# A change to a kernel

A Trainium2 kernel in Tile. Each change is traced through the code before it is run; then its result is given, and at the end why.

## The inputs

From the reference program:

~~~python
kernel_name = 'mk_adj_resnorm_d2_adj_512_022de6'
def setup_inputs(seed: int = 0):
    np.random.seed(seed)
    _w = jnp.asarray
    def _rec_inputs():
        import jax
        import jax.numpy as jnp
        _gk = jax.random.key(seed)
        x = -0.0002928 + 1 * jax.random.normal(jax.random.fold_in(_gk, 1), (32, 512, 512), jnp.float32)
        _w = (1.0 + jnp.arange(512, dtype=jnp.float32)) ** -0.5
        _w = _w / _w.mean()
        _pij = jnp.clip(0.03125 * _w[:, None] * _w[None, :], 0.0, 1.0)
        _a = jax.random.uniform(jax.random.fold_in(_gk, 2), (512, 512)) < _pij
        _a = jnp.logical_or(_a, jnp.eye(512, dtype=bool))
        _af = _a.astype(jnp.float32)
        adj = _af
        return x, adj
    x, adj = _rec_inputs()
    def _L0_gnn_setup():
        import jax, jax.numpy as jnp
        import numpy as np
        B, N, D = (4, 2048, 512)
        H, HD = (8, 64)
        key = jax.random.key(seed)
        ks = jax.random.split(key, 6)
        x = jax.random.normal(ks[0], (B, N, D), dtype=jnp.float32)
        adj = (jax.random.uniform(ks[1], (N, N)) < 0.1).astype(jnp.float32)
        adj = jnp.maximum(adj, jnp.eye(N, dtype=jnp.float32))
        s = 0.02
        Wq = jax.random.normal(ks[2], (D, H * HD), dtype=jnp.float32) * s
        Wk = jax.random.normal(ks[3], (D, H * HD), dtype=jnp.float32) * s
        Wv = jax.random.normal(ks[4], (D, H * HD), dtype=jnp.float32) * s
        bq = jnp.zeros((H * HD,), dtype=jnp.float32)
        bk = jnp.zeros((H * HD,), dtype=jnp.float32)
        bv = jnp.zeros((H * HD,), dtype=jnp.float32)
        return {'x': x, 'adj': adj, 'Wq': Wq, 'bq': bq, 'Wk': Wk, 'bk': bk, 'Wv': Wv, 'bv': bv}
    _L0_gnn_all = _L0_gnn_setup()
    _L0_gnn_in = {k: v for k, v in _L0_gnn_all.items() if k in ('Wq', 'bq', 'Wk', 'bk', 'Wv', 'bv', )}
    del _L0_gnn_all
    def _L1_gnn_setup():
        import jax, jax.numpy as jnp
        import numpy as np
        B, N, F_IN, F_OUT = (16, 2048, 512, 512)
        key = jax.random.key(seed)
        k1, k2, k3 = jax.random.split(key, 3)
        x = jax.random.normal(k1, (B, N, F_IN), dtype=jnp.float32)
        adj = jax.random.uniform(k2, (N, N), dtype=jnp.float32)
        bound = np.sqrt(6.0 / F_OUT)
        weight = jax.random.uniform(k3, (F_IN, F_OUT), dtype=jnp.float32, minval=-bound, maxval=bound)
        bias = jnp.zeros((F_OUT,), dtype=jnp.float32)
        return {'x': x, 'adj': adj, 'weight': weight, 'bias': bias}
    _L1_gnn_all = _L1_gnn_setup()
    _L1_gnn_in = {k: v for k, v in _L1_gnn_all.items() if k in ('weight', 'bias', )}
    del _L1_gnn_all
    return {
        "x": x,
        "adj": adj,
        "L0_gnn_Wq": _L0_gnn_in["Wq"],
        "L0_gnn_bq": _L0_gnn_in["bq"],
        "L0_gnn_Wk": _L0_gnn_in["Wk"],
        "L0_gnn_bk": _L0_gnn_in["bk"],
        "L0_gnn_Wv": _L0_gnn_in["Wv"],
        "L0_gnn_bv": _L0_gnn_in["bv"],
        "L1_gnn_weight": _L1_gnn_in["weight"],
        "L1_gnn_bias": _L1_gnn_in["bias"],
    }
~~~

## The kernel

This version passes the check below.

~~~python
from contextlib import ExitStack
import concourse.bass as bass
import concourse.tile as tile
from concourse import mybir
from concourse.bass import ts
from concourse.masks import make_identity
from concourse._compat import with_exitstack
F32 = mybir.dt.float32
I32 = mybir.dt.int32
BF16 = mybir.dt.bfloat16
F32R = mybir.dt.float32r
AF = mybir.ActivationFunctionType
ALU = mybir.AluOpType
AX = mybir.AxisListType
P = 128
H = 8
HD = 64
EPS = 1e-5
MASKED = -1e9
TINY = 1.1754943508222875e-38
CUT = 60.0
INV_LOW, INV_HIGH = 1e-25, 1e25
class InOrder:
    def __init__(self, tc, engine):
        self.tc, self.engine = tc, engine
    def __getattr__(self, name):
        op = getattr(self.engine, name)
        def pinned(*args, **kwargs):
            return self.tc.keep_in_program_order(op(*args, **kwargs))
        return pinned
@with_exitstack
def unshifted(
    ctx: ExitStack,
    tc: tile.TileContext,
    x: bass.AP,
    adj: bass.AP,
    Wq: bass.AP,
    bq: bass.AP,
    Wk: bass.AP,
    bk: bass.AP,
    Wv: bass.AP,
    bv: bass.AP,
    W1: bass.AP,
    b1: bass.AP,
    out: bass.AP,
):
    nc = tc.nc
    B, N, D = x.shape
    NT = N // P
    DT = D // P
    G = H // 2
    SCALE = 1.0 / HD**0.5
    tensor, vector, scalar, gpsimd = (InOrder(tc, e) for e in (nc.tensor, nc.vector, nc.scalar, nc.gpsimd))
    consts = ctx.enter_context(tc.tile_pool(name="consts", bufs=1))
    acts = ctx.enter_context(tc.tile_pool(name="acts", bufs=2))
    work = ctx.enter_context(tc.tile_pool(name="work", bufs=2))
    small = ctx.enter_context(tc.tile_pool(name="small", bufs=3))
    ps_mm = ctx.enter_context(tc.tile_pool(name="ps_mm", bufs=3, space=bass.MemoryType.PSUM))
    ps_sc = ctx.enter_context(tc.tile_pool(name="ps_sc", bufs=2, space=bass.MemoryType.PSUM))
    ps_av = ctx.enter_context(tc.tile_pool(name="ps_av", bufs=1, space=bass.MemoryType.PSUM))
    HALF = N // 2
    X, XT = {}, {}
    def load_x(b, j):
        if b == 0 and j == 1:
            X[b, j] = work.tile([P, 8, DT, 32], F32, name="x1", tag="e", bufs=4)
        else:
            X[b, j] = acts.tile([P, 8, DT, 32], F32, name="x", bufs=1)
        for q in range(4):
            nc.sync.dma_start(
                X[b, j][32 * q : 32 * (q + 1)],
                x[b, ts(j, HALF), ts(q, P)].rearrange("(k s) (t r) -> s k t r", s=32, r=32),
            )
    def turn(b, j):
        if j == 0:
            XT[b] = acts.tile([P, 7, 2, HALF], F32, name="xT", bufs=1)
        vector.transpose(
            XT[b][:, 2 * j : 2 * j + 2].rearrange("p i u (k s) -> p (i u) k s", s=32),
            X.pop((b, j)).rearrange("p k t r -> p t k r"),
        )
        if j == 0 and b:
            load_x(b, 1)
    def combine(b, at):
        t = XT[b]
        to, a, c = ((4, 2, 0), (5, 3, 4), (6, 3, 2), (2, 5, 1))[at]
        engine = gpsimd if b else vector
        engine.tensor_tensor(t[:, to], t[:, a], t[:, c], ALU.subtract)
    R = {}
    def load_residual(b, i):
        R[b, i] = work.tile([P, D], F32, name="xr", tag="ob", bufs=4)
        nc.sync.dma_start(R[b, i], x[b, ts(i, P), :])
    def load_parts(w, name, engine):
        t = consts.tile([P, 7, 2, HALF], F32, name=name)
        for i in range(2):
            for q in range(4):
                engine.dma_start(
                    t[32 * q : 32 * (q + 1), 2 * i : 2 * i + 2].rearrange("r j u o -> r (j u) o"),
                    w[ts(q, P), ts(i, HALF)].rearrange("(t r) o -> r t o", r=32),
                )
        return t
    def weigh(t, engine):
        engine.tensor_tensor(t[:, 4], t[:, 2], t[:, 3], ALU.add)
        engine.tensor_tensor(t[:, 5], t[:, 4], t[:, 0], ALU.subtract)
        engine.tensor_tensor(t[:, 6], t[:, 0], t[:, 2], ALU.subtract)
        engine.tensor_tensor(t[:, 2], t[:, 1], t[:, 5], ALU.subtract)
    def load_weight(w, name, pool=consts):
        t = pool.tile([P, DT, w.shape[1]], F32, name=name)
        nc.sync.dma_start(t, w.rearrange("(t p) o -> p t o", p=P))
        return t
    def load_row(v, name, engine):
        t = consts.tile([P, v.shape[0]], F32, name=name)
        engine.dma_start(t, bass.AP(tensor=v.tensor, offset=v.offset, ap=[[0, P], [1, v.shape[0]]]))
        return t
    def load_column(v, name):
        t = consts.tile([P, DT], F32, name=name)
        nc.sync.dma_start(t, v.rearrange("(t p) -> p t", p=P))
        return t
    load_x(0, 0)
    load_x(0, 1)
    wv = load_parts(Wv, "wv", nc.scalar)
    bv_r = load_row(bv, "bv_r", nc.scalar)
    bk_c = load_column(bk, "bk_c")
    bq_c = load_column(bq, "bq_c")
    wk = load_parts(Wk, "wk", nc.sync)
    wq = load_parts(Wq, "wq", nc.sync)
    adj_sb = acts.tile([P, NT, N], F32, name="yT")
    nc.sync.dma_start(adj_sb, adj.rearrange("(t p) o -> p t o", p=P))
    w1 = load_weight(W1, "w1")
    b1_r = load_row(b1, "b1_r", nc.sync)
    ident = consts.tile([P, P], F32, name="ident")
    make_identity(nc, ident)
    minus_half = consts.tile([P, NT], F32, name="minus_half")
    gpsimd.memset(minus_half, -0.5)
    sel = consts.tile([P, 2, 32], F32, name="sel")
    gpsimd.memset(sel, 0.0)
    for c in range(2):
        gpsimd.memset(sel[:, c, c : c + 1], 1.0)
    FINE = consts.tile([P, B], F32, name="fine")
    maskT = consts.tile([P, NT, N], BF16, name="maskT")
    adjT = consts.tile([P, NT, N], F32R, name="adjT")
    dis = consts.tile([P, NT], F32, name="dis")
    lost = consts.tile([P, NT], F32, name="lost")
    def adjacency(m):
        p = ps_mm.tile([P, N], F32, name="mm")
        for n in range(NT):
            tensor.transpose(p[:, ts(n, P)], adj_sb[:, n, ts(m, P)], ident)
        vector.tensor_scalar(maskT[:, m, :], p, 0.0, MASKED, op0=ALU.is_equal, op1=ALU.mult)
        vector.tensor_copy(adjT[:, m, :], p)
        off = work.tile([P, N], F32, name="off", tag="e", bufs=4)
        vector.tensor_tensor(off, p, adjT[:, m, :], ALU.not_equal)
        vector.tensor_reduce(lost[:, m : m + 1], off, AX.X, ALU.add)
    def degrees():
        deg = consts.tile([P, NT], F32, name="deg")
        vector.tensor_reduce(deg, adj_sb, AX.X, ALU.add)
        pos = consts.tile([P, NT], F32, name="pos")
        vector.tensor_scalar(pos, deg, 0.0, None, op0=ALU.is_gt)
        safe = consts.tile([P, NT], F32, name="safe")
        vector.tensor_scalar(safe, deg, TINY, None, op0=ALU.max)
        root = consts.tile([P, NT], F32, name="root")
        gpsimd.tensor_tensor(root, safe, minus_half, ALU.pow)
        vector.tensor_mul(dis, root, pos)
    KQ, V = {}, {}
    bias = consts.tile([P, 2, DT], F32, name="bias")
    step = consts.tile([P, 2, 2], F32, name="step")
    def biases():
        vector.tensor_copy(bias[:, 0], bk_c)
        vector.tensor_scalar(bias[:, 1], bq_c, SCALE, None, op0=ALU.mult)
        vector.tensor_sub(step, bias[:, :, 2:], bias[:, :, :2])
    def value_biases():
        vector.tensor_sub(bv_r[:, HALF:], bv_r[:, HALF:], bv_r[:, :HALF])
    def seven(multiply, first, middle, out):
        t = {}
        def piece(k, i, j):
            p = ps_mm.tile([P, 2, HALF], F32, name="mm")
            multiply(p, i, j)
            if k == 0:
                t["e1"] = work.tile([P, 2, HALF], F32, name="e1", bufs=1)
                first(t["e1"], p)
            elif k == 1:
                vector.tensor_add(out(0, 0), t["e1"], p)
            elif k == 2:
                t["u1"] = t["e1"]
                vector.tensor_add(t["u1"], t["e1"], p)
            elif k == 3:
                t["u2"] = work.tile([P, 2, HALF], F32, name="u2", bufs=1)
                middle(t["u2"], t["u1"], p)
            elif k == 4:
                vector.tensor_add(out(1, 1), t["u2"], p)
                vector.tensor_add(t["u1"], t["u1"], p)
            elif k == 5:
                vector.tensor_sub(out(1, 0), t["u2"], p)
            elif k == 6:
                vector.tensor_add(out(0, 1), t["u1"], p)
        order = [(0, 0), (1, 1), (5, 5), (6, 6), (4, 4), (3, 2), (2, 3)]
        return [(2.1, piece, (k, *args)) for k, args in enumerate(order)]
    def values_of(b):
        def multiply(p, i, j):
            for r in range(2):
                for u in range(2):
                    tensor.matmul(
                        p[:, r, :], XT[b][:, j, u, ts(r, P)], wv[:, i, u, :],
                        start=u == 0, stop=u == 1,
                    )
        def first(e1, p):
            V[b] = acts.tile([P, NT, D], F32, name="v")
            vector.tensor_add(e1, p, bv_r[:, None, :HALF].to_broadcast([P, 2, HALF]))
        def middle(u2, u1, p):
            vector.tensor_add(u2, u1, p)
            vector.tensor_add(u2, u2, bv_r[:, None, HALF:].to_broadcast([P, 2, HALF]))
        def out(i, j):
            return V[b][:, 2 * j : 2 * j + 2, ts(i, HALF)]
        return seven(multiply, first, middle, out)
    def keys_and_queries(b, r):
        def multiply(p, i, j):
            for c, w in enumerate((wk, wq)):
                for u in range(2):
                    tensor.matmul(
                        p[:, c, :], w[:, i, u, ts(r, P)], XT[b][:, j, u, :],
                        start=u == 0, stop=u == 1,
                    )
        def first(e1, p):
            for g in (r, r + 2):
                KQ[b, g] = acts.tile([P, 2, N], F32, name="kq", bufs=5)
            for c in range(2):
                scalar.activation(e1[:, c], p[:, c], AF.Identity, bias=bias[:, c, r : r + 1], scale=1.0)
        def middle(u2, u1, p):
            for c in range(2):
                vector.scalar_tensor_tensor(
                    u2[:, c], u1[:, c], step[:, c, r : r + 1], p[:, c], op0=ALU.add, op1=ALU.add
                )
        def out(i, j):
            return KQ[b, r + 2 * i][:, :, ts(j, HALF)]
        return seven(multiply, first, middle, out)
    def turns(b):
        return [(0, turn, (b, 0))], [(0, turn, (b, 1))] + [(0, combine, (b, k)) for k in range(4)]
    E, ACC, AV, SM, YT, HI, LO = {}, {}, {}, {}, {}, {}, {}
    def scores(s):
        b, g, jj = s
        E[s] = [work.tile([P, 2, N], F32, name="e", bufs=4) for _ in range(2)]
        for l in range(2):
            j = 2 * jj + l
            e = E[s][l]
            p = ps_sc.tile([P, 2, N], F32, name="sc")
            for k in range(2):
                r = slice(k * HD, (k + 1) * HD)
                tensor.matmul(p[:, k, :], KQ[b, g][r, 0, ts(j, P)], KQ[b, g][r, 1, :], start=True, stop=True)
            vector.scalar_tensor_tensor(
                e, p, CUT, maskT[:, j, None, :].to_broadcast([P, 2, N]), op0=ALU.min, op1=ALU.add
            )
            scalar.activation(e, e, AF.Exp)
        if jj == 0:
            ACC[b, g] = work.tile([P, 2, N], F32, name="acc", bufs=3)
            gpsimd.tensor_add(ACC[b, g], E[s][0], E[s][1])
        else:
            for l in range(2):
                gpsimd.tensor_add(ACC[b, g], ACC[b, g], E[s][l])
    def values(s):
        b, g, jj = s
        e = E.pop(s)
        if jj == 0:
            AV[b, g] = ps_av.tile([P, N], F32, name="av")
        av = AV[b, g]
        for l in range(2):
            j = 2 * jj + l
            for k in range(2):
                tensor.matmul(
                    av[k * HD : (k + 1) * HD, :], V[b][:, j, ts(2 * g + k, HD)], e[l][:, k, :],
                    start=j == 0, stop=j == NT - 1,
                )
        if jj == 0:
            return
        yb = work.tile([P, 4, NT, 32], F32, name="yb", bufs=1)
        vector.transpose(
            yb.rearrange("p l i s -> p i l s"), av.rearrange("p (i r l) -> p i l r", i=NT, l=4)
        )
        if g == ORDER[0]:
            YT[b] = acts.tile([P, NT, D], F32, name="yT")
        for q in range(4):
            nc.sync.dma_start(
                YT[b][:, :, (4 * g + q) * 32 : (4 * g + q + 1) * 32],
                yb[32 * q : 32 * (q + 1)],
            )
    def sums(b, c):
        p = ps_mm.tile([P, N], F32, name="mm")
        for q in range(4):
            tensor.matmul(
                p[32 * q : 32 * (q + 1), :], sel[:, c, :], ACC[b, ORDER[2 * c + q // 2]][:, q % 2, :],
                start=True, stop=True,
            )
        if c == 0:
            SM[b] = work.tile([P, N], F32, name="sT", bufs=1)
            scalar.copy(SM[b], p)
        else:
            vector.scalar_tensor_tensor(SM[b], p, 1e-36, SM[b], op0=ALU.max, op1=ALU.add)
    def statistics(y, mv, ve):
        st = small.tile([P, 6], F32, name="st")
        vector.bn_stats(st, y)
        vector.bn_aggr(mv, st)
        vector.tensor_scalar(ve, mv[:, 1:2], EPS, None, op0=ALU.add)
    def inverse_root(ve):
        rstd = small.tile([P, ve.shape[1]], F32, name="rstd")
        gpsimd.tensor_tensor(rstd, ve, minus_half[:, : ve.shape[1]], ALU.pow)
        return rstd
    def finish(b):
        t = {}
        def inverse():
            sT = SM.pop(b)
            p = ps_mm.tile([P, NT, 2, 2, 32], F32, name="mm")
            for i in range(NT):
                tensor.transpose(p[:, i].rearrange("p a k r -> p (a k r)"), sT[:, ts(i, P)], ident)
            t["inv"] = small.tile([P, NT, H], F32, name="inv")
            inv = t["inv"].rearrange("p i (a c k) -> p i a c k", a=2, c=2)
            for c in range(2):
                vector.reciprocal(inv[:, :, :, c], p[:, :, :, :, c])
        def judge():
            inv = t["inv"].rearrange("p i h -> p (i h)")
            low = small.tile([P, NT * H], F32, name="low")
            vector.tensor_scalar(low, inv, INV_LOW, None, op0=ALU.is_gt)
            vector.scalar_tensor_tensor(low, inv, INV_HIGH, low, op0=ALU.is_lt, op1=ALU.mult)
            vector.tensor_reduce(FINE[:, b : b + 1], low, AX.X, ALU.add)
        def add(i):
            y = YT[b][:, i, :]
            vector.tensor_mul(
                y.rearrange("p (h d) -> p h d", h=H), y.rearrange("p (h d) -> p h d", h=H),
                t["inv"][:, i, :, None].to_broadcast([P, H, HD]),
            )
            gpsimd.tensor_add(y, y, R.pop((b, i)))
        def measure(i):
            if i == 0:
                t["mv"] = small.tile([P, NT, 2], F32, name="mv1")
                t["ve"] = small.tile([P, NT], F32, name="ve1")
            statistics(YT[b][:, i, :], t["mv"][:, i, :], t["ve"][:, i : i + 1])
        def root():
            t["rstd"] = inverse_root(t["ve"])
        def norm(i):
            if i == 0:
                HI[b] = acts.tile([P, NT, D], F32R, name="hi", bufs=1)
                LO[b] = acts.tile([P, NT, D], F32R, name="lo", bufs=1)
            x1 = YT[b][:, i, :]
            vector.tensor_scalar(
                x1, x1, t["mv"][:, i, 0:1], t["rstd"][:, i : i + 1], op0=ALU.subtract, op1=ALU.mult
            )
            scalar.activation(HI[b][:, i, :], x1, AF.Copy, scale=dis[:, i : i + 1])
        def split(i):
            x1 = YT[b][:, i, :]
            vector.scalar_tensor_tensor(
                LO[b][:, i, :], x1, dis[:, i : i + 1], HI[b][:, i, :], op0=ALU.mult, op1=ALU.subtract
            )
            gpsimd.tensor_add(x1, x1, b1_r)
        order = [(0.6, inverse, ())] + [(0, add, (i,)) for i in range(NT)] + [(0, measure, (i,)) for i in range(NT)]
        order += [(0, root, ()), (0, judge, ()), (0, norm, (0,)), (0, norm, (1,)), (0, split, (0,)), (0, norm, (2,))]
        order += [(0, split, (1,)), (0, norm, (3,)), (0, split, (2,)), (0, split, (3,))]
        return order
    def weave(side, main):
        out, done = [], 0
        for k, piece in enumerate(main):
            due = len(side) * (k + 1) // len(main)
            out += side[done:due] + [piece]
            done = due
        return out + side[done:]
    def convolve(b):
        Z = {}
        Y = {}
        def first(d):
            if d == 0:
                Z[0] = acts.tile([P, DT, N], F32, name="zT", bufs=1)
            p = ps_mm.tile([P, N], F32, name="mm")
            for m in range(NT):
                tensor.matmul(p, HI[b][:, m, ts(d, P)], adjT[:, m, :], start=m == 0, stop=False)
                tensor.matmul(p, LO[b][:, m, ts(d, P)], adjT[:, m, :], start=False, stop=m == NT - 1)
            scalar.copy(Z[0][:, d, :], p)
        def second(n):
            p = ps_mm.tile([P, D], F32, name="mm")
            for d in range(DT):
                tensor.matmul(p, Z[0][:, d, ts(n, P)], w1[:, d, :], start=d == 0, stop=d == DT - 1)
            y = work.tile([P, D], F32, name="ob", bufs=4)
            vector.scalar_tensor_tensor(
                y, p, dis[:, n : n + 1], YT[b][:, n, :], op0=ALU.mult, op1=ALU.add
            )
            mv = small.tile([P, 2], F32, name="mv")
            ve = small.tile([P, 1], F32, name="ve")
            statistics(y, mv, ve)
            Y[n] = y, mv, inverse_root(ve)
        def store(n):
            y, mv, rstd = Y.pop(n)
            vector.tensor_scalar(y, y, mv[:, 0:1], rstd, op0=ALU.subtract, op1=ALU.mult)
            nc.sync.dma_start(out[b, ts(n, P), :], y)
        pieces = [(2, first, (d,)) for d in range(DT)]
        for n in range(NT):
            pieces.append((4, second, (n,)))
            if n:
                pieces.append((0, store, (n - 1,)))
        return pieces + [(0, store, (NT - 1,))]
    def run(pieces, share=1.0):
        due = share * sum(c for c, _, _ in pieces)
        done = 0
        while pieces and (done < due or share == 1.0):
            c, f, args = pieces.pop(0)
            f(*args)
            done += c
    ORDER = (0, 2, 1, 3)
    steps = [(b, g, jj) for b in range(B) for g in ORDER for jj in range(2)]
    S = len(steps)
    PER = 2 * G
    weigh(wv, gpsimd)
    run(sum(turns(0), []))
    weigh(wk, gpsimd)
    scalar.activation(wq[:, :4], wq[:, :4], AF.Copy, scale=SCALE)
    first = values_of(0)
    run(first[:2])
    value_biases()
    biases()
    if B > 1:
        load_x(1, 0)
    run(first[2:])
    masks = [(0, adjacency, (m,)) for m in range(NT)]
    first = keys_and_queries(0, 0)
    run(first[:1])
    weigh(wq, vector)
    run(first[1:])
    run(weave(masks, keys_and_queries(0, 1)))
    one, two = turns(1) if B > 1 else ([], [])
    run(one)
    side, late = [], []
    for k in range(S + 2):
        b, at = divmod(k, PER)
        if at == 2:
            run(side)
            if b:
                for i in range(NT):
                    load_residual(b - 1, i)
            if b + 2 < B:
                load_x(b + 2, 0)
            side = []
            if b + 1 < B:
                side = values_of(b + 1) + keys_and_queries(b + 1, 0) + keys_and_queries(b + 1, 1)
            if b == 0:
                side = side[:7] + [(0, degrees, ())] + side[7:] + (sum(turns(2), []) if B > 2 else [])
            elif b < B - 1:
                chain = finish(b - 1)
                side = chain[:1] + side[:1] + weave(chain[1:], side[1:])
                one, two = turns(b + 2) if b + 2 < B else ([], [])
                conv = convolve(b - 1)
                side = side + one + conv[:4] + weave(two, conv[4:])
            else:
                conv = convolve(b - 1)
                side = [(0.5, *piece[1:]) for piece in finish(b - 1)] + conv[:4]
                late = conv[4:]
        if k >= 2:
            pb, pg, pj = steps[k - 2]
            if pj == 1 and pg in ORDER[1::2]:
                sums(pb, ORDER.index(pg) // 2)
        if k < S:
            scores(steps[k])
        if k == 0:
            run(two)
        if 1 <= k <= S:
            values(steps[k - 1])
        run(side, 1.0 / (PER - (at - 2) % PER))
    run(side)
    for i in range(NT):
        load_residual(B - 1, i)
    run(weave(finish(B - 1), late))
    count = small.tile([P, 1], F32, name="count")
    vector.tensor_reduce(count, FINE, AX.X, ALU.add)
    more = small.tile([P, 1], F32, name="more")
    vector.tensor_reduce(more, lost, AX.X, ALU.add)
    vector.tensor_sub(count, count, more)
    ones = small.tile([P, 1], F32, name="ones")
    vector.memset(ones, 1.0)
    p = ps_mm.tile([1, 1], F32, name="mm")
    tensor.matmul(p, count, ones, start=True, stop=True)
    bad = small.tile([1, 1], I32, name="bad")
    vector.tensor_scalar(bad, p, -1.0, float(P * B * NT * H), op0=ALU.mult, op1=ALU.add)
    run(convolve(B - 1))
    return nc.values_load(bad, min_val=0, max_val=P * B * NT * H + N * N)
@with_exitstack
def general(
    ctx: ExitStack,
    tc: tile.TileContext,
    x: bass.AP,
    adj: bass.AP,
    Wq: bass.AP,
    bq: bass.AP,
    Wk: bass.AP,
    bk: bass.AP,
    Wv: bass.AP,
    bv: bass.AP,
    W1: bass.AP,
    b1: bass.AP,
    out: bass.AP,
):
    nc = tc.nc
    B, N, D = x.shape
    NT = N // P
    DT = D // P
    SCALE = 1.0 / HD**0.5
    consts = ctx.enter_context(tc.tile_pool(name="consts", bufs=1))
    acts = ctx.enter_context(tc.tile_pool(name="acts", bufs=2))
    work = ctx.enter_context(tc.tile_pool(name="work", bufs=3))
    small = ctx.enter_context(tc.tile_pool(name="small", bufs=4))
    ps_mm = ctx.enter_context(tc.tile_pool(name="ps_mm", bufs=2, space=bass.MemoryType.PSUM))
    ps_sc = ctx.enter_context(tc.tile_pool(name="ps_sc", bufs=2, space=bass.MemoryType.PSUM))
    ps_tr = ctx.enter_context(tc.tile_pool(name="ps_tr", bufs=2, space=bass.MemoryType.PSUM))
    ps_av = ctx.enter_context(tc.tile_pool(name="ps_av", bufs=2, space=bass.MemoryType.PSUM))
    X = {}
    def load_x(b):
        X[b] = acts.tile([P, NT, D], F32, name="x")
        nc.sync.dma_start(X[b], x[b].rearrange("(t p) d -> p t d", p=P))
    def load_weight(w, name, pool=consts):
        t = pool.tile([P, DT, w.shape[1]], F32, name=name)
        nc.sync.dma_start(t, w.rearrange("(t p) o -> p t o", p=P))
        return t
    def load_row(v, name):
        t = consts.tile([P, v.shape[0]], F32, name=name)
        nc.sync.dma_start(t, bass.AP(tensor=v.tensor, offset=v.offset, ap=[[0, P], [1, v.shape[0]]]))
        return t
    def load_column(v, name):
        t = consts.tile([P, DT], F32, name=name)
        nc.sync.dma_start(t, v.rearrange("(t p) -> p t", p=P))
        return t
    load_x(0)
    wq = load_weight(Wq, "wq")
    wk = load_weight(Wk, "wk")
    bk_c = load_column(bk, "bk_c")
    bq_c = load_column(bq, "bq_c")
    wv = load_weight(Wv, "wv")
    bv_r = load_row(bv, "bv_r")
    adj_sb = load_weight(adj, "ob", acts)
    w1 = load_weight(W1, "w1")
    b1_r = load_row(b1, "b1_r")
    ident = consts.tile([P, P], F32, name="ident")
    make_identity(nc, ident)
    minus_half = consts.tile([P, NT], F32, name="minus_half")
    nc.gpsimd.memset(minus_half, -0.5)
    bq_s = consts.tile([P, DT], F32, name="bq_s")
    nc.vector.tensor_scalar(bq_s, bq_c, SCALE, None, op0=ALU.mult)
    mask = consts.tile([P, NT, N], F32, name="mask")
    nc.vector.tensor_scalar(mask, adj_sb, 0.0, MASKED, op0=ALU.is_equal, op1=ALU.mult)
    naT = consts.tile([P, NT, N], F32, name="naT")
    def norm_adj():
        deg = consts.tile([P, NT], F32, name="deg")
        nc.vector.tensor_reduce(deg, adj_sb, AX.X, ALU.add)
        pos = consts.tile([P, NT], F32, name="pos")
        nc.vector.tensor_scalar(pos, deg, 0.0, None, op0=ALU.is_gt)
        safe = consts.tile([P, NT], F32, name="safe")
        nc.vector.tensor_scalar(safe, deg, TINY, None, op0=ALU.max)
        root = consts.tile([P, NT], F32, name="root")
        nc.gpsimd.tensor_tensor(root, safe, minus_half, ALU.pow)
        dis = consts.tile([P, NT], F32, name="dis")
        nc.vector.tensor_mul(dis, root, pos)
        for n in range(NT):
            nc.vector.tensor_scalar(adj_sb[:, n, :], adj_sb[:, n, :], dis[:, n : n + 1], None, op0=ALU.mult)
        for m in range(NT):
            p = ps_mm.tile([P, N], F32, name="mm")
            for n in range(NT):
                nc.tensor.transpose(p[:, ts(n, P)], adj_sb[:, n, ts(m, P)], ident)
            nc.vector.tensor_scalar(naT[:, m, :], p, dis[:, m : m + 1], None, op0=ALU.mult)
    QT, KT, V = {}, {}, {}
    def project(b):
        xb = X[b]
        xT = acts.tile([P, DT, N], F32, name="xT", bufs=1)
        for d in range(DT):
            p = ps_mm.tile([P, N], F32, name="mm")
            for n in range(NT):
                nc.tensor.transpose(p[:, ts(n, P)], xb[:, n, ts(d, P)], ident)
            nc.scalar.copy(xT[:, d, :], p)
        QT[b] = acts.tile([P, DT, N], F32, name="qT")
        KT[b] = acts.tile([P, DT, N], F32, name="kT")
        V[b] = acts.tile([P, NT, D], F32, name="v")
        for w, bias, scale, to in ((wk, bk_c, 1.0, KT[b]), (wq, bq_s, SCALE, QT[b])):
            for o in range(DT):
                p = ps_mm.tile([P, N], F32, name="mm")
                for d in range(DT):
                    nc.tensor.matmul(p, w[:, d, ts(o, P)], xT[:, d, :], start=d == 0, stop=d == DT - 1)
                nc.scalar.activation(to[:, o, :], p, AF.Identity, bias=bias[:, o : o + 1], scale=scale)
        for n in range(NT):
            p = ps_mm.tile([P, D], F32, name="mm")
            for d in range(DT):
                nc.tensor.matmul(p, xT[:, d, ts(n, P)], wv[:, d, :], start=d == 0, stop=d == DT - 1)
            nc.vector.tensor_add(V[b][:, n, :], p, bv_r)
    E, ET, SUMS, AV, X1 = {}, {}, {}, {}, {}
    def scores(s):
        b, i, h = s
        r = slice((h % 2) * HD, (h % 2 + 1) * HD)
        p = ps_sc.tile([P, N], F32, name="sc")
        nc.tensor.matmul(p, QT[b][r, h // 2, ts(i, P)], KT[b][r, h // 2, :], start=True, stop=True)
        neg = work.tile([P, N], F32, name="neg")
        low = small.tile([P, 1], F32, name="low")
        nc.vector.tensor_tensor_reduce(
            neg, p, mask[:, i, :], scale=-1.0, scalar=3.4028234663852886e38, op0=ALU.add, op1=ALU.min, accum_out=low
        )
        if h == 0:
            SUMS[b, i] = small.tile([P, H], F32, name="sums")
        E[s] = work.tile([P, N], F32, name="e", bufs=4)
        nc.scalar.activation(
            E[s], neg, AF.Exp, bias=low, scale=-1.0, accum_out=SUMS[b, i][:, h : h + 1]
        )
    def turn(s):
        e = E.pop(s)
        p = ps_tr.tile([P, NT, P], F32, name="tr")
        for j in range(NT):
            nc.tensor.transpose(p[:, j, :], e[:, ts(j, P)], ident)
        ET[s] = work.tile([P, NT, P], F32, name="eT")
        if s[2] % 2:
            nc.vector.tensor_copy(ET[s], p)
        else:
            nc.scalar.copy(ET[s], p)
    def layer_norm(to, y):
        st = small.tile([P, 6], F32, name="st")
        nc.vector.bn_stats(st, y)
        mv = small.tile([P, 2], F32, name="mv")
        nc.vector.bn_aggr(mv, st)
        ve = small.tile([P, 1], F32, name="ve")
        nc.vector.tensor_scalar(ve, mv[:, 1:2], EPS, None, op0=ALU.add)
        rstd = small.tile([P, 1], F32, name="rstd")
        nc.gpsimd.tensor_tensor(rstd, ve, minus_half[:, 0:1], ALU.pow)
        nc.vector.tensor_scalar(to, y, mv[:, 0:1], rstd, op0=ALU.subtract, op1=ALU.mult)
    def values(s):
        b, i, h = s
        if h == 0:
            AV[b, i] = ps_av.tile([P, H, HD], F32, name="av")
        av = AV[b, i]
        et = ET.pop(s)
        for j in range(NT):
            nc.tensor.matmul(
                av[:, h, :], et[:, j, :], V[b][:, j, ts(h, HD)], start=j == 0, stop=j == NT - 1
            )
        if h < H - 1:
            return
        inv = small.tile([P, H], F32, name="inv")
        nc.vector.reciprocal(inv, SUMS.pop((b, i)))
        y = work.tile([P, D], F32, name="y")
        nc.vector.tensor_mul(
            y.rearrange("p (h d) -> p h d", h=H), av, inv[:, :, None].to_broadcast([P, H, HD])
        )
        nc.gpsimd.tensor_add(y, y, X[b][:, i, :])
        if i == 0:
            X1[b] = acts.tile([P, NT, D], F32, name="x1")
        layer_norm(X1[b][:, i, :], y)
    def convolve(b):
        x1 = X1.pop(b)
        zT = acts.tile([P, DT, N], F32, name="zT", bufs=1)
        for d in range(DT):
            p = ps_mm.tile([P, N], F32, name="mm")
            for m in range(NT):
                nc.tensor.matmul(p, x1[:, m, ts(d, P)], naT[:, m, :], start=m == 0, stop=m == NT - 1)
            nc.scalar.copy(zT[:, d, :], p)
        ob = acts.tile([P, NT, D], F32, name="ob")
        for n in range(NT):
            xb1 = work.tile([P, D], F32, name="xb1", bufs=2)
            nc.gpsimd.tensor_add(xb1, x1[:, n, :], b1_r)
            p = ps_mm.tile([P, D], F32, name="mm")
            for d in range(DT):
                nc.tensor.matmul(p, zT[:, d, ts(n, P)], w1[:, d, :], start=d == 0, stop=d == DT - 1)
            y = work.tile([P, D], F32, name="y")
            nc.vector.tensor_add(y, p, xb1)
            layer_norm(ob[:, n, :], y)
        nc.sync.dma_start(out[b].rearrange("(t p) d -> p t d", p=P), ob)
    steps = [(b, i, h) for b in range(B) for i in range(NT) for h in range(H)]
    S = len(steps)
    PER = NT * H
    project(0)
    norm_adj()
    for k in range(S + 3):
        if k < S:
            b, at = divmod(k, PER)
            if at == PER // 2 and b + 1 < B:
                project(b + 1)
            scores(steps[k])
        if 2 <= k < S + 2:
            turn(steps[k - 2])
        if k >= 3:
            values(steps[k - 3])
            b, at = divmod(k - 3, PER)
            if at == 0 and b + 1 < B:
                load_x(b + 1)
            if at == 8 and b:
                convolve(b - 1)
    convolve(B - 1)
def kernel_body(tc: tile.TileContext, *args: bass.AP):
    bad = unshifted(tc, *args)
    with tc.If(bad > 0):
        general(tc, *args)
_INS = [
    "x",
    "adj",
    "L0_gnn_Wq",
    "L0_gnn_bq",
    "L0_gnn_Wk",
    "L0_gnn_bk",
    "L0_gnn_Wv",
    "L0_gnn_bv",
    "L1_gnn_weight",
    "L1_gnn_bias",
]
_OUTS = [((32, 512, 512), "float32")]
def kernel(**inputs):
    import numpy as _np
    import concourse.bacc as _bacc
    import concourse.tile as _tile
    from concourse import mybir as _mybir
    from concourse.bass_utils import run_bass_kernel_spmd as _run
    nc = _bacc.Bacc("TRN2", target_bir_lowering=False, num_devices=1)
    arrays, args = {}, []
    for name in _INS:
        a = _np.ascontiguousarray(inputs[name])
        arrays[f"in_{name}_dram"] = a
        args.append(nc.dram_tensor(f"in_{name}_dram", a.shape, _mybir.dt.from_np(a.dtype), kind="ExternalInput").ap())
    for i, (shape, dtype) in enumerate(_OUTS):
        dt = _mybir.dt.from_np(_np.dtype(dtype))
        args.append(nc.dram_tensor(f"out_{i}_dram", shape, dt, kind="ExternalOutput").ap())
    with _tile.TileContext(nc) as tc:
        kernel_body(tc, *args)
    r = _run(nc, [arrays], core_ids=[0])
    got = tuple(r.results[0][f"out_{i}_dram"] for i in range(len(_OUTS)))
    return got[0]
~~~

## The check

Each version is built for the chip and then run in the instruction-level simulator with its race detector on. The run must end, and the outputs must be finite and agree with the reference within bounds. A version can fail by a data race, a semaphore race, a deadlock, NaN or inf, wrong values, a read of memory that it has not written, or a refusal by the build. The simulator fills memory that was never written with NaN and refuses most reads of bytes that still belong to an earlier tile. Tile gives a tile its slot at its first write; tiles of one tag take their slots in the order in which the code first writes them, while other ready work may be reordered; a deadlock over slots is found when the kernel is built.

## Change 1, to the kernel above

~~~diff
--- before.py
+++ after.py
@@ -20,6 +20,7 @@
 TINY = 1.1754943508222875e-38
 CUT = 60.0
 INV_LOW, INV_HIGH = 1e-25, 1e25
+DEG_LOW, DEG_HIGH = 1e-12, 1e12
 class InOrder:
     def __init__(self, tc, engine):
         self.tc, self.engine = tc, engine
@@ -85,9 +86,10 @@
         engine = gpsimd if b else vector
         engine.tensor_tensor(t[:, to], t[:, a], t[:, c], ALU.subtract)
     R = {}
-    def load_residual(b, i):
-        R[b, i] = work.tile([P, D], F32, name="xr", tag="ob", bufs=4)
-        nc.sync.dma_start(R[b, i], x[b, ts(i, P), :])
+    def load_residual(b):
+        R[b] = acts.tile([P, NT, D], F32, name="xr", tag="zT", bufs=1)
+        for i in range(NT):
+            nc.sync.dma_start(R[b][:, i, :], x[b, ts(i, P), :])
     def load_parts(w, name, engine):
         t = consts.tile([P, 7, 2, HALF], F32, name=name)
         for i in range(2):
@@ -97,15 +99,14 @@
                     w[ts(q, P), ts(i, HALF)].rearrange("(t r) o -> r t o", r=32),
                 )
         return t
+    def weigh_part(t, engine, at):
+        to, a, c, op = (
+            (4, 2, 3, ALU.add), (5, 4, 0, ALU.subtract), (6, 0, 2, ALU.subtract), (2, 1, 5, ALU.subtract)
+        )[at]
+        engine.tensor_tensor(t[:, to], t[:, a], t[:, c], op)
     def weigh(t, engine):
-        engine.tensor_tensor(t[:, 4], t[:, 2], t[:, 3], ALU.add)
-        engine.tensor_tensor(t[:, 5], t[:, 4], t[:, 0], ALU.subtract)
-        engine.tensor_tensor(t[:, 6], t[:, 0], t[:, 2], ALU.subtract)
-        engine.tensor_tensor(t[:, 2], t[:, 1], t[:, 5], ALU.subtract)
-    def load_weight(w, name, pool=consts):
-        t = pool.tile([P, DT, w.shape[1]], F32, name=name)
-        nc.sync.dma_start(t, w.rearrange("(t p) o -> p t o", p=P))
-        return t
+        for at in range(4):
+            weigh_part(t, engine, at)
     def load_row(v, name, engine):
         t = consts.tile([P, v.shape[0]], F32, name=name)
         engine.dma_start(t, bass.AP(tensor=v.tensor, offset=v.offset, ap=[[0, P], [1, v.shape[0]]]))
@@ -124,12 +125,19 @@
     wq = load_parts(Wq, "wq", nc.sync)
     adj_sb = acts.tile([P, NT, N], F32, name="yT")
     nc.sync.dma_start(adj_sb, adj.rearrange("(t p) o -> p t o", p=P))
-    w1 = load_weight(W1, "w1")
+    w1 = consts.tile([P, 7, 2, HALF], F32, name="w1")
+    for i in range(2):
+        nc.sync.dma_start(
+            w1[:, 2 * i : 2 * i + 2].rearrange("p j u o -> p (j u) o"),
+            W1[:, ts(i, HALF)].rearrange("(t p) o -> p t o", p=P),
+        )
     b1_r = load_row(b1, "b1_r", nc.sync)
     ident = consts.tile([P, P], F32, name="ident")
     make_identity(nc, ident)
     minus_half = consts.tile([P, NT], F32, name="minus_half")
     gpsimd.memset(minus_half, -0.5)
+    half = consts.tile([P, NT], F32, name="half")
+    gpsimd.memset(half, 0.5)
     sel = consts.tile([P, 2, 32], F32, name="sel")
     gpsimd.memset(sel, 0.0)
     for c in range(2):
@@ -148,16 +156,17 @@
         off = work.tile([P, N], F32, name="off", tag="e", bufs=4)
         vector.tensor_tensor(off, p, adjT[:, m, :], ALU.not_equal)
         vector.tensor_reduce(lost[:, m : m + 1], off, AX.X, ALU.add)
+    deg = consts.tile([P, NT], F32, name="deg")
+    rdeg = consts.tile([P, NT], F32, name="rdeg")
+    eps2 = consts.tile([P, NT], F32, name="eps2")
+    plain = consts.tile([P, NT], F32, name="plain")
     def degrees():
-        deg = consts.tile([P, NT], F32, name="deg")
         vector.tensor_reduce(deg, adj_sb, AX.X, ALU.add)
-        pos = consts.tile([P, NT], F32, name="pos")
-        vector.tensor_scalar(pos, deg, 0.0, None, op0=ALU.is_gt)
-        safe = consts.tile([P, NT], F32, name="safe")
-        vector.tensor_scalar(safe, deg, TINY, None, op0=ALU.max)
-        root = consts.tile([P, NT], F32, name="root")
-        gpsimd.tensor_tensor(root, safe, minus_half, ALU.pow)
-        vector.tensor_mul(dis, root, pos)
+        gpsimd.tensor_tensor(dis, deg, minus_half, ALU.pow)
+        gpsimd.tensor_tensor(rdeg, deg, half, ALU.pow)
+        vector.tensor_scalar(eps2, deg, EPS, None, op0=ALU.mult)
+        vector.tensor_scalar(plain, deg, DEG_LOW, None, op0=ALU.is_gt)
+        vector.scalar_tensor_tensor(plain, deg, DEG_HIGH, plain, op0=ALU.is_lt, op1=ALU.mult)
     KQ, V = {}, {}
     bias = consts.tile([P, 2, DT], F32, name="bias")
     step = consts.tile([P, 2, 2], F32, name="step")
@@ -291,15 +300,23 @@
             scalar.copy(SM[b], p)
         else:
             vector.scalar_tensor_tensor(SM[b], p, 1e-36, SM[b], op0=ALU.max, op1=ALU.add)
-    def statistics(y, mv, ve):
+    def statistics(y, mv):
         st = small.tile([P, 6], F32, name="st")
         vector.bn_stats(st, y)
         vector.bn_aggr(mv, st)
-        vector.tensor_scalar(ve, mv[:, 1:2], EPS, None, op0=ALU.add)
-    def inverse_root(ve):
-        rstd = small.tile([P, ve.shape[1]], F32, name="rstd")
-        gpsimd.tensor_tensor(rstd, ve, minus_half[:, : ve.shape[1]], ALU.pow)
-        return rstd
+    def roots(mv, eps):
+        ve = small.tile([P, NT], F32, name="ve")
+        if eps is None:
+            vector.tensor_scalar(ve, mv[:, :, 1], EPS, None, op0=ALU.add)
+        else:
+            vector.tensor_tensor(ve, mv[:, :, 1], eps, ALU.add)
+        low = small.tile([P, NT], F32, name="nmu")
+        vector.tensor_scalar(low, mv[:, :, 0], -1.0, None, op0=ALU.mult)
+        rstd = small.tile([P, NT], F32, name="rstd")
+        gpsimd.tensor_tensor(rstd, ve, minus_half, ALU.pow)
+        add = small.tile([P, NT], F32, name="add")
+        gpsimd.tensor_tensor(add, low, rstd, ALU.mult)
+        return rstd, add
     def finish(b):
         t = {}
         def inverse():
@@ -323,21 +340,20 @@
                 y.rearrange("p (h d) -> p h d", h=H), y.rearrange("p (h d) -> p h d", h=H),
                 t["inv"][:, i, :, None].to_broadcast([P, H, HD]),
             )
-            gpsimd.tensor_add(y, y, R.pop((b, i)))
+            gpsimd.tensor_add(y, y, R[b][:, i, :])
         def measure(i):
             if i == 0:
-                t["mv"] = small.tile([P, NT, 2], F32, name="mv1")
-                t["ve"] = small.tile([P, NT], F32, name="ve1")
-            statistics(YT[b][:, i, :], t["mv"][:, i, :], t["ve"][:, i : i + 1])
+                t["mv"] = small.tile([P, NT, 2], F32, name="mv")
+            statistics(YT[b][:, i, :], t["mv"][:, i, :])
         def root():
-            t["rstd"] = inverse_root(t["ve"])
+            t["rstd"], t["add"] = roots(t["mv"], None)
         def norm(i):
             if i == 0:
                 HI[b] = acts.tile([P, NT, D], F32R, name="hi", bufs=1)
                 LO[b] = acts.tile([P, NT, D], F32R, name="lo", bufs=1)
             x1 = YT[b][:, i, :]
-            vector.tensor_scalar(
-                x1, x1, t["mv"][:, i, 0:1], t["rstd"][:, i : i + 1], op0=ALU.subtract, op1=ALU.mult
+            scalar.activation(
+                x1, x1, AF.Identity, bias=t["add"][:, i : i + 1], scale=t["rstd"][:, i : i + 1]
             )
             scalar.activation(HI[b][:, i, :], x1, AF.Copy, scale=dis[:, i : i + 1])
         def split(i):
@@ -346,10 +362,13 @@
                 LO[b][:, i, :], x1, dis[:, i : i + 1], HI[b][:, i, :], op0=ALU.mult, op1=ALU.subtract
             )
             gpsimd.tensor_add(x1, x1, b1_r)
+        def grow(i):
+            x1 = YT[b][:, i, :]
+            scalar.activation(x1, x1, AF.Copy, scale=rdeg[:, i : i + 1])
         order = [(0.6, inverse, ())] + [(0, add, (i,)) for i in range(NT)] + [(0, measure, (i,)) for i in range(NT)]
         order += [(0, root, ()), (0, judge, ()), (0, norm, (0,)), (0, norm, (1,)), (0, split, (0,)), (0, norm, (2,))]
-        order += [(0, split, (1,)), (0, norm, (3,)), (0, split, (2,)), (0, split, (3,))]
-        return order
+        order += [(0, split, (1,)), (0, norm, (3,)), (0, split, (2,)), (0, grow, (0,)), (0, split, (3,))]
+        return order + [(0, grow, (i,)) for i in range(1, NT)]
     def weave(side, main):
         out, done = [], 0
         for k, piece in enumerate(main):
@@ -358,38 +377,74 @@
             done = due
         return out + side[done:]
     def convolve(b):
-        Z = {}
-        Y = {}
+        t = {}
         def first(d):
             if d == 0:
-                Z[0] = acts.tile([P, DT, N], F32, name="zT", bufs=1)
+                t["z"] = acts.tile([P, 4, 2, HALF], F32, name="zT", bufs=1)
             p = ps_mm.tile([P, N], F32, name="mm")
             for m in range(NT):
                 tensor.matmul(p, HI[b][:, m, ts(d, P)], adjT[:, m, :], start=m == 0, stop=False)
                 tensor.matmul(p, LO[b][:, m, ts(d, P)], adjT[:, m, :], start=False, stop=m == NT - 1)
-            scalar.copy(Z[0][:, d, :], p)
-        def second(n):
-            p = ps_mm.tile([P, D], F32, name="mm")
-            for d in range(DT):
-                tensor.matmul(p, Z[0][:, d, ts(n, P)], w1[:, d, :], start=d == 0, stop=d == DT - 1)
-            y = work.tile([P, D], F32, name="ob", bufs=4)
-            vector.scalar_tensor_tensor(
-                y, p, dis[:, n : n + 1], YT[b][:, n, :], op0=ALU.mult, op1=ALU.add
-            )
-            mv = small.tile([P, 2], F32, name="mv")
-            ve = small.tile([P, 1], F32, name="ve")
-            statistics(y, mv, ve)
-            Y[n] = y, mv, inverse_root(ve)
+            i, u = divmod(d, 2)
+            for j in range(2):
+                scalar.copy(t["z"][:, 2 * j + i, u, :], p[:, ts(j, HALF)])
+        def slot(k):
+            return t["z"][:, k] if k < 4 else t["parts"][:, k - 4]
+        def combine(at):
+            if at == 0:
+                t["parts"] = acts.tile([P, 3, 2, HALF], F32, name="parts", tag="hi", bufs=1)
+            to, a, c = ((4, 2, 0), (5, 3, 4), (6, 3, 2), (2, 5, 1))[at]
+            gpsimd.tensor_tensor(slot(to), slot(a), slot(c), ALU.subtract)
+        def of(tile, i, j):
+            return tile[:, 2 * j : 2 * j + 2, ts(i, HALF)]
+        def second(k, i, j):
+            p = ps_mm.tile([P, 2, HALF], F32, name="mm")
+            for r in range(2):
+                for u in range(2):
+                    tensor.matmul(
+                        p[:, r, :], slot(j)[:, u, ts(r, P)], w1[:, i, u, :], start=u == 0, stop=u == 1
+                    )
+            if k == 0:
+                t["y"] = acts.tile([P, NT, D], F32, name="y", tag="lo", bufs=1)
+                t["e1"] = work.tile([P, 2, HALF], F32, name="e1", bufs=1)
+                scalar.copy(t["e1"], p)
+            y = t["y"]
+            if k == 0:
+                vector.tensor_add(of(y, 0, 0), of(YT[b], 0, 0), p)
+            elif k == 1:
+                vector.tensor_add(of(y, 0, 0), of(y, 0, 0), p)
+            elif k == 2:
+                vector.tensor_add(t["e1"], t["e1"], p)
+                gpsimd.tensor_add(of(y, 0, 1), of(YT[b], 0, 1), t["e1"])
+            elif k == 3:
+                t["u2"] = work.tile([P, 2, HALF], F32, name="u2", bufs=1)
+                vector.tensor_add(t["u2"], t["e1"], p)
+                gpsimd.tensor_add(of(y, 1, 0), of(YT[b], 1, 0), t["u2"])
+                gpsimd.tensor_add(of(y, 1, 1), of(YT[b], 1, 1), t["u2"])
+            elif k == 4:
+                vector.tensor_add(of(y, 0, 1), of(y, 0, 1), p)
+            elif k == 5:
+                vector.tensor_sub(of(y, 1, 0), of(y, 1, 0), p)
+            elif k == 6:
+                vector.tensor_add(of(y, 0, 1), of(y, 0, 1), p)
+                vector.tensor_add(of(y, 1, 1), of(y, 1, 1), p)
+        def measure(n):
+            if n == 0:
+                t["mv"] = small.tile([P, NT, 2], F32, name="mv2")
+            statistics(t["y"][:, n, :], t["mv"][:, n, :])
+        def root():
+            t["rstd"], t["add"] = roots(t["mv"], eps2)
         def store(n):
-            y, mv, rstd = Y.pop(n)
-            vector.tensor_scalar(y, y, mv[:, 0:1], rstd, op0=ALU.subtract, op1=ALU.mult)
+            y = t["y"][:, n, :]
+            scalar.activation(y, y, AF.Identity, bias=t["add"][:, n : n + 1], scale=t["rstd"][:, n : n + 1])
             nc.sync.dma_start(out[b, ts(n, P), :], y)
-        pieces = [(2, first, (d,)) for d in range(DT)]
-        for n in range(NT):
-            pieces.append((4, second, (n,)))
-            if n:
-                pieces.append((0, store, (n - 1,)))
-        return pieces + [(0, store, (NT - 1,))]
+        order = [(0, 0), (1, 1), (5, 5), (6, 6), (2, 3), (3, 2), (4, 4)]
+        return (
+            [(2.1, first, (d,)) for d in range(DT)],
+            [(0, combine, (k,)) for k in range(4)],
+            [(2.1, second, (k, *args)) for k, args in enumerate(order)],
+            [(0, measure, (n,)) for n in range(NT)] + [(0, root, ())] + [(0, store, (n,)) for n in range(NT)],
+        )
     def run(pieces, share=1.0):
         due = share * sum(c for c, _, _ in pieces)
         done = 0
@@ -420,31 +475,37 @@
     run(weave(masks, keys_and_queries(0, 1)))
     one, two = turns(1) if B > 1 else ([], [])
     run(one)
-    side, late = [], []
+    side, late, rest = [], [], []
     for k in range(S + 2):
         b, at = divmod(k, PER)
         if at == 2:
             run(side)
             if b:
-                for i in range(NT):
-                    load_residual(b - 1, i)
+                load_residual(b - 1)
             if b + 2 < B:
                 load_x(b + 2, 0)
             side = []
             if b + 1 < B:
                 side = values_of(b + 1) + keys_and_queries(b + 1, 0) + keys_and_queries(b + 1, 1)
             if b == 0:
-                side = side[:7] + [(0, degrees, ())] + side[7:] + (sum(turns(2), []) if B > 2 else [])
+                w1_parts = [(0, weigh_part, (w1, gpsimd, i)) for i in range(4)]
+                side = side[:7] + [(0, degrees, ())] + weave(w1_parts, side[7:])
+                side += sum(turns(2), []) if B > 2 else []
             elif b < B - 1:
                 chain = finish(b - 1)
-                side = chain[:1] + side[:1] + weave(chain[1:], side[1:])
                 one, two = turns(b + 2) if b + 2 < B else ([], [])
-                conv = convolve(b - 1)
-                side = side + one + conv[:4] + weave(two, conv[4:])
+                first, parts, second, norm = convolve(b - 1)
+                head, chain = chain[:1], chain[1:]
+                chain = chain[:1] + rest[:3] + chain[1:3] + rest[3:5] + chain[3:5] + rest[5:] + chain[5:]
+                side = head + side[:1] + weave(chain, side[1:-2]) + side[-2:]
+                side = side[:-2] + first + parts[:2] + side[-2:-1] + parts[2:3] + side[-1:] + one
+                side += weave(two[:1] + parts[3:], second[:2]) + weave(two[1:], second[2:6]) + norm[:1] + second[6:]
+                side += norm[1:2]
+                rest = norm[2:]
             else:
-                conv = convolve(b - 1)
-                side = [(0.5, *piece[1:]) for piece in finish(b - 1)] + conv[:4]
-                late = conv[4:]
+                first, parts, second, norm = convolve(b - 1)
+                side = rest + [(0.5, *piece[1:]) for piece in finish(b - 1)] + first + parts[:3]
+                late = parts[3:] + second + norm
         if k >= 2:
             pb, pg, pj = steps[k - 2]
             if pj == 1 and pg in ORDER[1::2]:
@@ -457,22 +518,23 @@
             values(steps[k - 1])
         run(side, 1.0 / (PER - (at - 2) % PER))
     run(side)
-    for i in range(NT):
-        load_residual(B - 1, i)
+    load_residual(B - 1)
     run(weave(finish(B - 1), late))
     count = small.tile([P, 1], F32, name="count")
     vector.tensor_reduce(count, FINE, AX.X, ALU.add)
     more = small.tile([P, 1], F32, name="more")
     vector.tensor_reduce(more, lost, AX.X, ALU.add)
     vector.tensor_sub(count, count, more)
+    vector.tensor_reduce(more, plain, AX.X, ALU.add)
+    vector.tensor_add(count, count, more)
     ones = small.tile([P, 1], F32, name="ones")
     vector.memset(ones, 1.0)
     p = ps_mm.tile([1, 1], F32, name="mm")
     tensor.matmul(p, count, ones, start=True, stop=True)
     bad = small.tile([1, 1], I32, name="bad")
-    vector.tensor_scalar(bad, p, -1.0, float(P * B * NT * H), op0=ALU.mult, op1=ALU.add)
-    run(convolve(B - 1))
-    return nc.values_load(bad, min_val=0, max_val=P * B * NT * H + N * N)
+    vector.tensor_scalar(bad, p, -1.0, float(P * B * NT * H + N), op0=ALU.mult, op1=ALU.add)
+    run(sum(convolve(B - 1), []))
+    return nc.values_load(bad, min_val=0, max_val=P * B * NT * H + N * N + N)
 @with_exitstack
 def general(
     ctx: ExitStack,
~~~

### Trace

1. Hunks in order.
- `DEG_LOW`, `DEG_HIGH`: new constants.
- `load_residual(b)`: one tile [P,4,512] in `acts`, tag `zT`, bufs=1.
- `weigh_part`: splits `weigh`; `load_weight` is removed.
- `w1` becomes [P,7,2,256]; `half` is new.
- `deg`, `rdeg`, `eps2`, `plain` are new consts; `degrees` is rewritten.
- `statistics` and `roots`: small tags `ve`, `nmu`, `rstd`, `add`.
- `finish`: the norm moves to ScalarE; `grow` is new.
- `convolve`: seven products; `z` on tag `zT`, `parts` on `hi`, `y` on `lo`, plus `e1` and `u2`, all bufs=1.
- Schedule: `rest`, `late`, `w1_parts`.
- Count: `plain` is added, the constant grows by N.

2. Space, in KiB per partition. Consts: wv, wk, wq, w1 at 14 each = 56; bv_r 2, b1_r 2, ident 0.5, sel 0.25, maskT 4, adjT 8; sum 72.75. Acts: x 4, xT 14, yT 16, v 16, kq 5×4 = 20, hi 8, lo 8, zT 8; sum 94. Work: e 16, e1 2, u2 2, acc 12, yb 2, sT 2; sum 36. Tag `ob` (4×2) has lost both users. The total is 202.75 plus small tiles. The old total was 202.75 − 6 + 8 = 204.75, so large tiles shrink by 2048 B. The additions are five consts and about three small tags at three bufs, 16 to 32 B of data each: under 1 KiB even at 64 B a slot. `parts` needs 6 KiB of an 8 KiB slot. Space does not grow.

3. Layouts. `w1` slot 2i+j, index u, holds row tile t = 2j+u and column half i. `first` writes `t["z"][:, 2 * j + i, u, :]` with d = 2i+u and node half j. With W slots 0=W00, 1=W10, 2=W01, 3=W11 and z slots 0=Z(d0,n0), 1=Z(d1,n0), 2=Z(d0,n1), 3=Z(d1,n1), the contraction index is the partition plus u on both operands. This is the slot meaning of `wv` and `XT` in `values_of`.

4. Algebra of `second`. Products by k: P0=(0,0), P1=(1,1), P5=(5,5), P6=(6,6), then (2,3), (3,2), (4,4). The passing `seven` forms out(0,0)=P0+P1, u1=P0+P5, u2=u1+P6, out(1,1)=u2+P44, out(1,0)=u2−P32, out(0,1)=u1+P44+P23. The new code gives of(0,0)=YT+P0+P1; of(0,1)=YT+u1, +P23 at k=4, +P44 at k=6; of(1,0)=YT+u2, −P32 at k=5; of(1,1)=YT+u2, +P44 at k=6. All four match, and `of` slices as `out` does. Each `p[:, r, :]` group finishes (`stop=u == 1`) before the next `start` in the bank, which clears bits and keeps data.

5. Scaling. The old sum was y = dis·p + (x1+b1). After `grow` the sum is p + rdeg·(x1+b1) = rdeg·y. The variance scales by deg and `eps2` = deg·EPS, so the normalised result is equal. The identity in `adj` gives deg ≥ 1, so `dis` is finite. `grow(i)` follows `split(i)` for i = 0 to 3 in `order`. `plain` sums to 128×4 = 512 = N, so `bad` stays 0. `degrees` runs in the b=0 side, before any reader; `w1_parts` too.

6. Is `z` slot 2 overwritten too early? `parts[3]` rewrites slot 2, which combines 0 and 2 read earlier in code order. It precedes `second[0]` in the weave, and only k=5 reads slot 2 afterwards, wanting the combined value. Slots 4 to 6 are written by `parts[:3]` before k=2, 3, 6.

7. Tag `zT`, one slot. Code order is R[0], z(0), R[1], z(1). R[b−1] is loaded at `at == 2` after `run(side)`, which has issued every `second` of b−2, the last readers of z(b−2). z(b−1) is first written in `first`, after all four `add`. In the tail, `load_residual(B - 1)` is written in code before `late`, which still reads z(30) in `parts[3]` and `second`. R[31] must therefore wait until second k=6 of batch 30 is done. Does anything in `late` wait on R[31]?

8. The tail weave. `finish` has 1+4+4+2+8+... = 23 pieces (inverse, 4 add, 4 measure, root, judge, 4 norm, 4 split, 4 grow). `late` has 1+7+9 = 17. `due = 23*(k+1)//17` gives 1, 2, 4, 5, 6, 8, 9. The order is: inverse, parts[3], add0, second0, add1, add2, second1, add3, second2, measure0, second3, measure1, measure2, second4, and so on.

9. Following it. `add(0)` issues `gpsimd.tensor_add(y, y, R[b][:, i, :])`, which needs the R[31] DMA. That DMA needs the `zT` slot, released after the matmuls of second4, second5 and second6 read z(30). `InOrder` pins each engine to program order. On GpSimd, add0 stands before second2's `gpsimd.tensor_add(of(y, 0, 1), ...)`, so that add is blocked behind R[31]. On VectorE, measure0's `bn_stats` reads YT[31] after the GpSimd add, so it waits on R[31]; it stands before second3's `vector.tensor_add(t["u2"], t["e1"], p)`. The PSUM tile of second3 is then never released, nor those of second4 and second5, whose vector readers queue behind. `ps_mm` has bufs=3: second3, second4, second5 fill it, and second6 has no slot. Second6 reads `slot(4)`, which is `parts`, not z.

10. Correcting step 9. The last reader of z is k=5, `slot(2)`; k=4 reads `slot(3)`; k=6 reads `parts`. So the release needs the matmuls through second5 only. Slots for second3, 4, 5 need the release of inverse's p and second0 to second2. Their vector readers: second0's and second1's adds follow the `tensor_mul` of add0 to add2, which do not read R; second2's `vector.tensor_add(t["e1"], t["e1"], p)` follows add3's mul and precedes measure0. All three slots free without R[31], and `parts[3]` precedes add0 on GpSimd. Second5's matmuls can run, z(30) is released, R[31] loads, and the chain unwinds with no slot to spare. No other `mm` tile is taken between second3 and second5. The sync queue is not pinned, and earlier DMAs on it do not wait on R[31].

11. Tags `hi` and `lo` in the tail. Further `due` values are 10, 12, 13, 14. Side index 11 is norm0. Main index 6 (second5) follows 9 side pieces, index 7 (second6) follows 10, index 8 (measure0 of batch 30) follows 12. So norm0 and its HI[31] write come after second6, which frees `parts`. Side index 13 is split0, issued at due 14, before main index 10 (measure2 of batch 30). `split(0)` first writes LO[31] on VectorE, tag `lo`, bufs=1. That slot holds y(30) until measure2, measure3, root and the four stores finish. Recount of step 8: 1+4+4+1+1+4+4+4 = 23 stands, and order positions are root 9, judge 10, norm0 11, norm1 12, split0 13. Measure2's `bn_stats` on y(30) is pinned on VectorE behind split0's `scalar_tensor_tensor`, which waits for y(30) to be released. This cycle holds on every schedule.

12. Steady state, briefly. `rest` (measure2, measure3, root, 4 stores) is placed within the first five chain pieces, ahead of `norm` and `split`, so `lo` frees in time there. In the last branch `rest` comes first. `e1` users alternate in code order.

13. Weighing. Values, space and the `zT` wait close. The one-slot tag `lo` in `run(weave(finish(B - 1), late))` makes LO[31] wait for readers of y(30) pinned behind its own writer. The forecast is a slot deadlock found at build.

Verdict before the run: it deadlocks (chance of passing: 6 in 100).

### Result

The version deadlocked.

~~~text
DeadlockException: Deadlock detected!
Tile lo_17468 (needed by I-17480, InstTensorScalarPtr from kernel.py::30) is waiting for a slot of tag 'lo' (without tag= or offset=, a tile's tag is its name) of pool 'acts' (bufs=1); all of that tag's slots are held by y_17391.
If the tiles on a line above must be live at the same time, raise bufs= for their tag or give some of them another tag.
  line 774, in kernel: with _tile.TileContext(nc) as tc:
~~~

## Trying a fix

Step 11 found it: `lo_17468`, needed by I-17480, is LO[31] at its first write in `split(0)`, and `y_17391` is y(30), holding the one slot of `lo`. A repair must place every piece of `late` before `split(0)`, piece 13 of `finish(B - 1)`.

~~~diff
--- before.py
+++ after.py
@@ -520,5 +520,6 @@
     run(side)
     load_residual(B - 1)
-    run(weave(finish(B - 1), late))
+    chain = finish(B - 1)
+    run(weave(chain[:13], late) + chain[13:])
     count = small.tile([P, 1], F32, name="count")
     vector.tensor_reduce(count, FINE, AX.X, ALU.add)
~~~

All four measures, the root and the stores of batch 30 now precede `split(0)`, so y(30) leaves `lo` without its writer. The new `due` values put `parts[3]` before `add(0)` and `measure(0)` of batch 31 after second5. Second3 to second5 still fill three `mm` slots, which lets z(30) finish and R[31] load. No space is added. A numerical or race fault hidden by the build stop remains the main risk. Chance of passing: 87 in 100.

The patched version passed the check.

The pass confirms that ending `late` before `split(0)` closes the wait; the patched version was not run on a chip. It cures the fault and gives up the weave of the last ten `finish` pieces.

"A repair must place every piece of `late`" is too strong: `LO[31]` could take the idle tag `xT`. "Second3 to second5 still fill three `mm` slots" is false: second3's VectorE reader now precedes `measure(0)`, so its slot can free.

## Why change 1 failed

The rule comes from the slot rule in the check and from `InOrder`: on a tag with bufs=1, a tile waits at its first write until its tag's slot is released, so no read or write of the holder may be pinned behind that write, or behind an instruction that waits for it. Before the change the same kind of weave was safe, because y lived on tag `ob` with bufs=4, apart from the one-slot tag of `LO`.

On a chip. The build stops while the instructions are being ordered, so no program exists and nothing reaches a chip.

The trace in hindsight. Step 11 decided it, with the right cause, and the patched version bears it out: only the tail order was changed.

Step 9 is false in "released after the matmuls of second4, second5 and second6 read z(30)". Second6 reads `slot(4)`, which is `parts`; the last reader of z is second5, as step 10 corrected. Step 7 makes the same error in "R[31] must therefore wait until second k=6 of batch 30 is done": the wait ends with the matmuls of k=5. Step 9's "The PSUM tile of second3 is then never released" falls by step 10 as well: once R[31] loads, `measure(0)` can run, and second3's VectorE add after it. Step 6 is false in "It precedes `second[0]` in the weave": `weave(two[:1] + parts[3:], second[:2])` puts `parts[3]` between `second[0]` and `second[1]`, and only in `late` and in the final `convolve` does it come first. This is harmless, since `second[0]` reads slot 0. Step 1 counts `deg` as a new const, but it was already a `consts` tile inside `degrees`. Step 2 is therefore false in "The additions are five consts": four are new, `half`, `rdeg`, `eps2` and `plain`, and three, `pos`, `safe` and `root`, are gone, so its bound on the space holds.

The pass shows that the `zT` wait closes in the patched order. It does not test step 10's unwinding in the old weave, where `measure(0)` stood before second3's VectorE add; that order with `lo` cured alone was not run. No second fault showed.

To carry over. When a change makes another tile share a tag whose slots can all be held, as with bufs=1, in a kernel whose engines are pinned to program order, expand each woven schedule by index, the tail separately from the steady state. Check that no read or write of the holding tile stands, on its own engine, behind the next tile's first write or behind an instruction that waits for that write.
